# A change to a kernel

A Trainium2 kernel in raw Bass. Each change is traced through the code before it is run; then its result is given, and at the end why.

## The inputs

The reference program's inputs, by name, type and shape:

~~~text
x: float32 [2, 1024, 256]
ctx_768: float32 [2, 77, 192]
L0_attn_Wq: float32 [256, 256]
L0_attn_Wk: float32 [256, 256]
L0_attn_Wv: float32 [256, 256]
L0_attn_Wo: float32 [256, 256]
L0_attn_last_k_init: float32 [63, 16, 16]
L0_attn_last_v_init: float32 [63, 16, 16]
L0_xattn_w_q: float32 [256, 1024]
L0_xattn_w_k: float32 [192, 1024]
L0_xattn_w_v: float32 [192, 1024]
L0_xattn_w_out: float32 [1024, 256]
L0_xattn_b_out: float32 [256]
L0_ffn_shared_w1: float32 [256, 1024]
L0_ffn_shared_b1: float32 [1024]
L0_ffn_shared_w2: float32 [1024, 256]
L0_ffn_shared_b2: float32 [256]
L0_ffn_router_w: float32 [256, 8]
L0_ffn_router_b: float32 [8]
L0_ffn_exp_w1: float32 [8, 256, 1024]
L0_ffn_exp_b1: float32 [8, 1024]
L0_ffn_exp_w2: float32 [8, 1024, 256]
L0_ffn_exp_b2: float32 [8, 256]
~~~

## The kernel

This version passes the check below. Parts that the changes do not touch are left out, as marked.

~~~python
import numpy as np
import concourse.bass as bass
from concourse import mybir
from concourse.alu_op_type import AluOpType as ALU
ACT = mybir.ActivationFunctionType
AX = mybir.AxisListType
F32 = mybir.dt.float32
F32R = mybir.dt.float32r
BF16 = mybir.dt.bfloat16
I32 = mybir.dt.int32
U32 = mybir.dt.uint32
P = 128
# ... lines 13 to 15 left out
class Region:
    def __init__(self, nc, start, end):
        self.nc, self.at, self.end = nc, start, end
    def place(self, name, shape, dtype):
        size = int(np.prod(shape[1:])) * (2 if dtype == BF16 else 4)
        t = self.nc.alloc_sbuf_tensor_at(name, shape, dtype, offset=self.at)
        self.at += (size + 63) // 64 * 64
        assert self.at <= self.end, (name, self.at, self.end)
        return t
# ... lines 25 to 33 left out
def decoder_layer(nc, x, ctx, wq, wk, wv, wo, last_k, last_v, xq, xk, xv, xo, xb,
                  sw1, sb1, sw2, sb2, rw, rb, ew1, eb1, ew2, eb2, out):
    B, L, D = x.shape
    TOK = B * L
    NT = TOK // P
# ... lines 39 to 41 left out
    DC = D // P
    CK, CD = ctx.shape[1:]
# ... lines 44 to 46 left out
    HP = XA // P
# ... lines 48 to 50 left out
    E, _, FF = ew1.shape
    KF = FF // P
    BLOCKS = (2 * TOK) // P + E
    HROW = 32
    HG = H * HROW // P
    KW = P + W
    b1_rows = nc.dram_tensor("b1_rows", [3, E + 1, FF], BF16, kind="Internal").ap()
    b2_rows = nc.dram_tensor("b2_rows", [3, E + 2, D], BF16, kind="Internal").ap()
    slot_x = nc.dram_tensor("slot_x", [BLOCKS * P, D], F32, kind="Internal").ap()
    slot_y = nc.dram_tensor("slot_y", [BLOCKS * P, D], F32, kind="Internal").ap()
# ... lines 61 to 63 left out
    top = nc.sbuf_usable_end
    keep = Region(nc, base, base + 24 * 1024)
    X = keep.place("X", [P, NT, D], F32)
# ... lines 67 to 71 left out
    before = keep.place("before", [P, P], F32)
    rw_sb = keep.place("rw_sb", [P, DC, E], F32)
    rb_sb = keep.place("rb_sb", [1, E], F32)
    minus_half = keep.place("minus_half", [P, 1], F32)
    b_out = keep.place("b_out", [P, D], F32)
    zeros = keep.place("zeros", [P, D], F32)
    r1 = keep.at
    R1 = 48 * 1024
# ... lines 80 to 90 stand in the diff
    VWh = reg.place("VWh", [P, B, FC, D], F32R)
    VWl = reg.place("VWl", [P, B, FC, D], F32R)
    reg = Region(nc, r3, top)
# ... lines 94 to 99 left out
    qs = reg.place("qs", [P, H, 64], F32)
    ks = reg.place("ks", [P, H, 64], F32)
    r3b = reg.at
# ... lines 103 to 106 left out
    idle = Region(nc, r1 + 4 * WN, r2)
    qe = [idle.place(f"qe{i}", [P, H // 2, P], F32R) for i in range(2)]
    qo = [idle.place(f"qo{i}", [P, H // 2, P], F32R) for i in range(2)]
    kst = [idle.place(f"kst{i}", [P, H // 2, W + KW], F32R) for i in range(2)]
    V = [reg.place(f"V{i}", [P, H, HROW], F32) for i in range(2)]
    vprev = [reg.place(f"vprev{i}", [P, H, HROW], F32) for i in range(2)]
# ... lines 113 to 120 left out
    reg = Region(nc, r1, r2)
    wqT = reg.place("wqT", [P, HP, D], F32)
    xo_sb = reg.place("xo_sb", [P, HP, D], F32)
    KB = reg.place("KB", [P, B, HP, 2 * CK], F32)
# ... lines 125 to 128 left out
    reg = Region(nc, r3b, top)
    VZ = P + 2 * CK + P
    VB = reg.place("VB", [P, HP, B, VZ], F32)
    reg = Region(nc, r2, r3)
# ... lines 133 to 136 left out
    reg = Region(nc, r2 + 2 * 4 * B * DC * FL + 4 * B * FC * D, r3)
    bias1 = reg.place("bias1", [E + 1, FF], F32)
# ... lines 139 to 145 stand in the diff
    XN3c = reg.place("XN3c", [P, D], F32)
    xn2 = reg.place("xn2", [P, D], F32)
# ... lines 148 to 152 left out
    pth = reg.place("pth", [P, FC, P], F32R)
    ptl = reg.place("ptl", [P, FC, P], F32R)
# ... lines 155 to 170 stand in the diff
    run = [reg.place(f"run{i}", [P, NT, E], F32) for i in range(3)]
    pairs_i = reg.place("pairs_i", [1, 1], I32)
# ... lines 173 to 175 left out
    gate = reg.place("gate", [P, NT, 2], F32)
    destf = reg.place("destf", [P, 2, NT], F32)
    dest = reg.place("dest", [P, 2, NT], I32)
    iota8 = reg.place("iota8", [P, E], F32)
    iotab = reg.place("iotab", [1, BLOCKS], F32)
    counts = [reg.place(f"counts{i}", [P, E], F32) for i in range(4)]
    countsi = [reg.place(f"countsi{i}", [P, E], I32) for i in range(2)]
    owner8 = reg.place("owner8", [1, BLOCKS, E], F32)
    owner = [reg.place(f"owner{i}", [1, BLOCKS], F32) for i in range(2)]
# ... lines 185 to 192 stand in the diff
    rank_ps, total_ps = PQ[0][:, 0, 0:NT * E], PQ[0][:, 1, 0:NT * E]
    run0 = run[2][:, :, :]
    sems = {}
    def sem(name):
        sems[name] = nc.alloc_semaphore(name)
        return sems[name]
# ... lines 199 to 203 left out
    passed = sem("passed")
    def pass_waits(eng):
        eng.sem_inc(passed, 1)
    ld = {n: sem("ld_" + n) for n in ("x", "w4", "ctx", "last", "lastv", "xq", "xk", "xv", "xo", "bias",
# ... lines 208 to 213 stand in the diff
    wo_padded = sem("wo_padded")
    ks_hi, ks_lo, ks_dup = sem("ks_hi"), sem("ks_lo"), sem("ks_dup")
    a_names = ("ln", "xn", "xT", "xh", "xl", "qkv", "hi", "lo", "v", "qT", "qE", "qO", "kT",
               "kA", "kD", "pA", "pD", "S", "max", "exp", "tr", "ev0", "ev1", "pv", "rc", "rd", "rT", "rS", "on", "oh",
               "ol", "op", "x1")
    a = {n: sem("a_" + n) for n in a_names}
    a_vp = [sem("a_vp0"), sem("a_vp1")]
    a_k0 = sem("a_k0")
    c_names = ("ln", "xn", "xT", "xh", "xl", "S", "max", "sub", "exp", "sum", "rd", "nrm", "pT", "ph", "pl", "o",
               "x2", "bo", "ln3", "xn3", "x3c", "x3T", "x3", "lg", "lgc", "wh", "wl")
    c = {n: sem("c_" + n) for n in c_names}
    rt, rt_act, rt_pe, rt_idx, rt_done = (sem(n) for n in ("rt", "rt_act", "rt_pe", "rt_idx", "rt_done"))
    ld_raw, ld_raw_pool, w_split = sem("ld_raw"), sem("ld_raw_pool"), sem("w_split")
    zeroed, scattered, z_made = sem("zeroed"), sem("scattered"), sem("z_made")
    f_names = ("xT", "xh", "xl", "up", "act", "hT", "hh", "hl", "dn", "y")
    f = {n: sem("f_" + n) for n in f_names}
    f_x = [sem("f_x0"), sem("f_x1")]
    f_st = [sem("f_st0"), sem("f_st1")]
    g_y = [sem("g_y0"), sem("g_y1")]
    g_add, g_done, g_mid = sem("g_add"), sem("g_done"), sem("g_mid")
    credited = [*a.values(), *c.values(), *f.values(), *a_vp, *f_st]
    C = CREDIT
    block_ctx = nc.Block()
    block = block_ctx.__enter__()
# ... lines 238 to 242 left out
        return P if n < FC - 1 else FLAST
    @block.sync
# ... lines 245 to 251 stand in the diff
        for t, w, s in ((xk_sb, xk, "xk"), (xv_sb, xv, "xv")):
            sp.dma_start(t[:, 0, :], w[0:P, :]).then_inc(ld[s], 16)
            sp.dma_start(t[0:CD - P, 1, :], w[P:CD, :]).then_inc(ld[s], 16)
        sp.dma_start(xo_sb[:, :, :], xo.rearrange("(c p) n -> p c n", p=P)).then_inc(ld["xo"], 16)
        sp.dma_start(X[:, :, :], xf).then_inc(ld["x"], 16)
        sp.wait_ge(bias_split, 6)
        for r in range(3):
            sp.dma_start(b1_rows[r], bias1p[:, r, :]).then_inc(ld["brow"], 16)
            sp.dma_start(b2_rows[r], bias2p[:, r, :]).then_inc(ld["brow"], 16)
        sp.wait_ge(p_pe, CHUNKS)
        sp.dma_start(raw[:, 0:DC * FF].rearrange("p (c f) -> p c f", c=DC),
                     sw1.rearrange("(c p) f -> p c f", p=P)).then_inc(ld_raw, 16)
        sp.dma_start(raw[:, DC * FF:].rearrange("p (c n) -> p c n", c=KF),
                     sw2.rearrange("(c p) n -> p c n", p=P)).then_inc(ld_raw, 16)
        def prev_values(t, k):
# ... lines 267 to 273 stand in the diff
                src = V[1 - k % 2][W:P, :, :]
            for n in range(2):
                half = vprev[k % 2][n * W:(n + 1) * W, n:H:2, :]
                sp.dma_start(half, src[:, n:H:2, :]).then_inc(a_vp[k % 2], 16)
        with sp.Fori(0, B) as b:
            prev_values(b * TB, 0)
            prev_values(b * TB + 1, 1)
# ... lines 281 to 286 stand in the diff
            sp.dma_start(slot_tiles[bass.ds(t, 1)].rearrange("t p d -> p (t d)"), zeros[:, :]).then_inc(zeroed, 16)
        slot_out = slot_y.rearrange("(t p) d -> t p d", p=P)
        with sp.Fori(2 * NT, BLOCKS) as t:
            sp.dma_start(slot_out[bass.ds(t, 1)].rearrange("t p d -> p (t d)"), zeros[:, :]).then_inc(zeroed, 16)
        def raw_weights(e):
            sp.wait_ge(w_split, 2 * (e + 1))
            sp.dma_start(raw[:, 0:DC * FF].rearrange("p (c f) -> p c f", c=DC),
# ... lines 294 to 305 stand in the diff
        sp.wait_ge(c["x3c"], C + NT)
        with sp.Fori(0, NT // 2) as j:
# ... lines 308 to 313 stand in the diff
        def slots(i, par, on):
            if on[0]:
                sp.wait_ge(f["xT"], C + i - 1)
                sp.dma_start(xf_sb[par][:, :], slot_tiles[bass.ds(i - NT, 1)].rearrange("t p d -> p (t d)")).then_inc(f_x[par], 16)
            if on[2]:
                sp.wait_ge(f["y"], C + i - 1)
                sp.dma_start(slot_out[bass.ds(i - 2 - NT, 1)].rearrange("t p d -> p (t d)"), y_sb[par][:, :]).then_inc(f_st[par], 16)
        sweep(sp, NT, pairs, slots)
        sp.wait_ge(g_done, 16 * NT)
    @block.gpsimd
# ... lines 324 to 337 stand in the diff
            steps += 1
            ins.then_inc(made_steps, 1)
        pool.memset(zeros[:, :], 0.0).then_inc(z_made, 1)
        pool.wait_ge(z_made, 1)
        did(pool.memset(ident[:, :], 0.0))
        did(pool.memset(identb[:, :], 0.0))
        did(pool.memset(ones[:, :], 1.0))
        did(pool.memset(onesb[:, :], 1.0))
# ... lines 346 to 351 stand in the diff
        pool.wait_ge(made_steps, steps)
        for m in (ident, identb):
            did(pool.affine_select(out=m[:, :], in_=m[:, :], compare_op=ALU.not_equal, fill=1.0,
# ... lines 355 to 360 stand in the diff
            did(pool.affine_select(out=own, in_=own, compare_op=ALU.is_ge, fill=MASKED, base=0,
                                   pattern=[[-1, P]], channel_multiplier=1))
        did(pool.affine_select(out=prev, in_=prev, compare_op=ALU.is_ge, fill=MASKED, base=-1,
                               pattern=[[0, 2], [1, W]], channel_multiplier=-1))
        pool.wait_ge(made_steps, steps)
# ... lines 366 to 375 stand in the diff
        pool.wait_ge(ld["lastv"], 32)
        pool.wait_ge(ld["last"], 16)
        pool.sem_inc(made, 1)
        pool.wait_ge(ks_hi, 1)
        pool.tensor_copy(ks[0:W, :, 32:48], ks[0:W, :, 0:16]).then_inc(ks_dup, 1)
        pool.wait_ge(p_pe, CHUNKS)
# ... lines 382 to 407 stand in the diff
        pool.wait_ge(a["x1"], C + NT)
        pool.wait_ge(ld_raw, 32)
        def cross(i, par, on):
# ... lines 411 to 414 left out
            if on[1]:
                t = i - 1
                pool.wait_ge(c["xn"], C + t + 1)
                xt = X[:, bass.ds(t, 1), :].rearrange("p t d -> p (t d)")
                pool.tensor_tensor(xt, xt, b_out[:, :], ALU.add).then_inc(c["bo"], 1)
                part = bass.ds(t * (WN // NT), WN // NT)
                high, low = wts[:, 0, 0, part], wts[:, 0, 1, part]
                pool.tensor_copy(high, raw[:, part]).then_inc(c["wh"], 1)
                pool.wait_ge(c["wh"], C + t + 1)
                pool.tensor_tensor(low, raw[:, part], high.bitcast(F32), ALU.subtract).then_inc(c["wl"], 1)
            if on[1]:
                pool.wait_ge(c["rd"], C + t + 1)
                pr = prob2[1 - par][:, :, :]
                pool.tensor_tensor(pr, pr, den2[:, 1, :].unsqueeze(2).broadcast_to([P, XH, CK]), ALU.mult).then_inc(c["nrm"], 1)
# ... lines 429 to 431 left out
        pool.wait_ge(c["x2"], C + NT)
# ... lines 433 to 436 left out
        pool.iota(iotab[:, :], pattern=[[1, BLOCKS]], base=0, channel_multiplier=0,
                  allow_small_or_imprecise_dtypes=True).then_inc(rt_idx, 1)
        pool.wait_ge(rt_idx, 2)
        split_weights(1)
        pool.wait_ge(zeroed, 16 * (2 * BLOCKS - 2 * NT))
        pool.wait_ge(rt_done, 1)
        for t in range(NT):
# ... lines 444 to 456 stand in the diff
                pool.dma_start(raw[:, 0:DC * FF].rearrange("p (c f) -> p c f", c=DC),
                               ew1[g].rearrange("(c p) f -> p c f", p=P)).then_inc(ld_raw_pool, 16)
                pool.dma_start(raw[:, DC * FF:].rearrange("p (c n) -> p c n", c=KF),
                               ew2[g].rearrange("(c p) n -> p c n", p=P)).then_inc(ld_raw_pool, 16)
        pairs = pool.value_load(ends[0:1, E:E + 1], min_val=NT, max_val=BLOCKS // 2)
        pool.wait_ge(f_st[0], pairs * 16 + C)
# ... lines 463 to 474 stand in the diff
    BANKS = ((PQ[0][:, 0, :], 0, 6), (PQ[0][:, 1, :], 6, 12), (PQ[1][:, 0, :], 12, XH))
# ... lines 476 to 485 left out
    def tile_of(t):
        return X[:, bass.ds(t, 1), :].rearrange("p t d -> p (t d)")
# ... lines 488 to 504 left out
    def twice(keys):
        return keys.unsqueeze(2).broadcast_to([P, keys.shape[1], 2, W])
# ... lines 507 to 509 left out
    def _(pe):
        def begins(n):
            if n >= 4:
# ... lines 513 to 519 stand in the diff
            for n in range(3):
                for r in range(DC):
# ... lines 522 to 531 left out
        pe.wait_ge(ld["ctx"], 16)
# ... lines 533 to 544 left out
        pe.wait_ge(ld["xq"], 16)
# ... lines 546 to 554 left out
        for first, w_sb, s in ((CH_K, xk_sb, "xk"), (CH_V, xv_sb, "xv")):
            pe.wait_ge(ld[s], 32)
            for ch in range(2):
                ps = begins(first + ch)
                for p in range(4):
                    o = ps[:, p // 2, p % 2 * B * CK:(p % 2 + 1) * B * CK]
                    at = (4 * ch + p) * P
# ... lines 562 to 566 left out
        for n in range(8):
            b, ch, half = n // 4, n // 2 % 2, n % 2
            ps = begins(CH_A + n)
            for p in range(4):
                last = pe.matmul(ps[:, p // 2, p % 2 * 2 * CK:(p % 2 + 1) * 2 * CK],
                                 wqT[:, 4 * half + p, ch * P:(ch + 1) * P], KB[:, b, 4 * half + p, :],
                                 start=True, stop=True)
            last.then_inc(p_pe, 1)
        pe.wait_ge(ld["xo"], 16)
        pe.wait_ge(p_act, CH_V + 2)
        pe.wait_ge(p_dve, CH_V + 2)
        for n, (b, c0) in enumerate(VW_CH):
            ps = begins(CH_VW + n)
            for ch in range(c0, min(c0 + 4, FC)):
# ... lines 581 to 583 left out
                for p in over:
                    at = P + ch * P - 2 * CK * p
                    last = pe.matmul(o, VB[:, p, b, at:at + M], xo_sb[:, p, :],
                                     start=p == over[0], stop=p == over[-1])
# ... lines 588 to 594 stand in the diff
                    for s in ("qE", "qO", "kA", "kD"):
                        pe.wait_ge(a[s], C + i)
# ... lines 597 to 605 left out
                pe.matmul(ps[:, KW:2 * KW], qo[1 - par][:, u, :], kst[1 - par][:, u, 0:KW],
# ... lines 607 to 616 left out
            def output(w):
# ... lines 618 to 625 left out
                at = w % 8
# ... lines 627 to 633 left out
            for u in range(8):
# ... lines 635 to 648 left out
                if on[2] and u == 1:
                    pe.wait_ge(a["rd"], C + i - 1)
                    pe.wait_ge(a["x1"], C + i - 2)
# ... lines 652 to 688 left out
        pe.wait_ge(a["x1"], C + NT)
        def cross(i, par, on):
# ... lines 691 to 730 left out
            if on[3]:
# ... lines 732 to 736 left out
                for ch in range(DC):
                    last = pe.matmul(cross_l, x3t[:, ch, :], rw_sb[:, ch, :], start=False, stop=ch == 1)
                last.then_inc(c["lg"], 1)
            if on[2]:
                batch = bass.ds((i - 2) // TB, 1)
                pe.wait_ge(c["x2"], C + i - 2)
                for k, (c0, c1) in enumerate(TCH):
# ... lines 744 to 749 left out
        pe.wait_ge(ld["small"], 48)
# ... lines 751 to 754 left out
        def experts(routed):
            def body(i, par, on):
                def weights_of(block, rows):
                    if not routed:
                        return (lambda part, lo, n: wts[:, 0, part, lo:lo + n]), (lambda n, at: rows[0:3, at:at + n])
# ... lines 760 to 766 stand in the diff
                            lambda n, at: rows[0:3, bass.ds(stage * width + at, n)])
                if on[1]:
                    weight, bias = weights_of(i - 1, b1r)
# ... lines 770 to 773 left out
                    for n in range(2):
                        pe.matmul(ps[:, n, :], onesb[0:3, :], bias(512, n * 512), start=True, stop=False)
                    for ch in range(DC):
                        for part in range(2):
                            for n in range(2):
                                pe.matmul(ps[:, n, :], fxh[:, ch, :], weight(part, ch * FF + n * 512, 512), start=False, stop=False)
                        for n in range(2):
                            last = pe.matmul(ps[:, n, :], fxl[:, ch, :], weight(0, ch * FF + n * 512, 512), start=False, stop=ch == 1)
# ... lines 782 to 788 left out
                if on[2]:
                    weight, bias = weights_of(i - 2, b2r)
                    pe.wait_ge(f["hl"], C + (i - 1) * 2)
                    pe.wait_ge(f["y"], C + i - 2)
                    pe.matmul(down_y, onesb[0:3, :], bias(D, 0), start=True, stop=False)
                    for k in range(KF):
                        last = split_product(pe, down_y, (hth[:, k, :], htl[:, k, :]),
                                             [weight(part, DC * FF + k * D, D) for part in range(2)], False, k == KF - 1)
                    last.then_inc(f["dn"], 1)
# ... lines 798 to 805 left out
        pe.wait_ge(ld["b1r"], 32)
# ... lines 807 to 809 left out
        pairs = pe.value_load(ends[0:1, E:E + 1], min_val=NT, max_val=BLOCKS // 2)
        sweep(pe, NT, pairs, experts(True))
    @block.scalar
# ... lines 813 to 819 stand in the diff
            copy(WTh[:, ch, :], PQ[CH_WT + ch][:, :, :].rearrange("p a n -> p (a n)")[:, 0:3 * D]).then_inc(p_act, 1)
# ... lines 821 to 825 left out
        copy(kinit[:, 0:4, :], PQ[CH_KI % 4][:, 0, 0:4 * W].rearrange("p (a w) -> p a w", a=4)).then_inc(p_act, 1)
# ... lines 827 to 832 stand in the diff
                for q in range(2):
                    for r in range(2):
# ... lines 835 to 837 left out
                        if first == CH_K:
                            last = copy(KB[half, :, p, r * CK:(r + 1) * CK], src, XD ** -0.5)
                        else:
                            last = copy(VB[half, p, :, P + r * CK:P + (r + 1) * CK], src)
# ... lines 842 to 847 left out
        for n, (b, c0) in enumerate(VW_CH):
# ... lines 849 to 852 left out
            else:
                copy(VWh[:, b, c0, :], ps[:, 0, 0:D])
# ... lines 855 to 861 stand in the diff
                n, is_on, _ = unit(i, par, on, w)
                if is_on and w % 2:
# ... lines 864 to 877 left out
                if on[0] and u == 3:
# ... lines 879 to 881 left out
                    for m, at, scale in ((qs[:, :, 0:32], 0, DH ** -0.5), (ks[:, :, :], D, 1.0)):
# ... lines 883 to 886 left out
                    copy(V[par][:, :, 0:DH], self_qkv[:, 1, 0:D].rearrange("p (h d) -> p h d", h=H)).then_inc(a["v"], 1)
# ... lines 888 to 908 left out
        act.wait_ge(a["x1"], C + NT)
        def cross(i, par, on):
# ... lines 911 to 925 left out
            if on[1]:
# ... lines 927 to 930 left out
                for h in range(h0, h1):
                    last = nc.scalar.activation(prob2[1 - par][:, h, :], ps[:, h * CK:(h + 1) * CK], ACT.Exp,
                                                bias=negm2[:, h:h + 1], accum_out=den2[:, 0, h:h + 1])
# ... lines 934 to 940 left out
        def experts(routed):
            def body(i, par, on):
# ... lines 943 to 949 left out
                if on[2] and routed:
                    act.wait_ge(f["dn"], C + i - 1)
                    act.wait_ge(f_st[par], (i - par - 2 - NT) * 8 + C)
                    copy(y_sb[par][:, :], down_y).then_inc(f["y"], 1)
                if on[1]:
                    for n in range(2):
                        act.wait_ge(f["hT"], C + (i - 1) * 2 + n + 1)
                        copy(hth[:, 4 * n:4 * n + 4, :], down_t[:, n, :].rearrange("p (a n) -> p a n", a=4)).then_inc(f["hh"], 1)
# ... lines 958 to 960 left out
        pairs = act.value_load(ends[0:1, E:E + 1], min_val=NT, max_val=BLOCKS // 2)
        sweep(act, NT, pairs, experts(True))
        for t in range(NT):
            act.wait_ge(g_add, 2 * (t + 1))
            act.dma_start(of[:, t, :], X[:, t, :]).then_inc(g_done, 16)
    @block.vector
    def _(dve):
        def less_high(o, whole, high):
            return dve.tensor_tensor(o, whole, high.bitcast(F32), ALU.subtract)
        steps = 0
        def step(ins):
            nonlocal steps
# ... lines 973 to 980 stand in the diff
        dve.wait_ge(ld["bias"], 80)
        for whole, parts in ((bias1, bias1p), (bias2, bias2p)):
# ... lines 983 to 999 left out
        dve.tensor_copy(kinit[:, 4:8, :], PQ[CH_KI % 4][:, 1, 0:4 * W].rearrange("p (a w) -> p a w", a=4)).then_inc(p_dve, 1)
# ... lines 1001 to 1006 stand in the diff
                for q in range(2):
                    for r in range(2):
# ... lines 1009 to 1011 left out
                        if first == CH_K:
                            last = dve.tensor_scalar(KB[half, :, p, r * CK:(r + 1) * CK], src, XD ** -0.5, None, ALU.mult)
                        else:
                            last = dve.tensor_copy(VB[half, p, :, P + r * CK:P + (r + 1) * CK], src)
# ... lines 1016 to 1022 left out
        dve.wait_ge(ld["brow"], 96)
        for n, (b, c0) in enumerate(VW_CH):
# ... lines 1025 to 1033 left out
        def layer_norm_steps(o, tile, st, s, free):
# ... lines 1035 to 1037 left out
            def variance(t):
# ... lines 1039 to 1042 left out
                dve.tensor_scalar(st[:, 7:8], st[:, 7:8], EPS, None, ALU.add).then_inc(s, 1)
            def normalized(t):
                dve.wait_ge(s, C + t * 4 + 4)
                dve.wait_ge(free, C + t)
# ... lines 1047 to 1053 stand in the diff
                w = u - 2
                n, is_on, _ = unit(i, par, on, w)
# ... lines 1056 to 1059 left out
                if on[2] and u == 0:
# ... lines 1061 to 1064 left out
                    dve.tensor_copy(rden[:, :, :], den[:, par, :].unsqueeze(2).broadcast_to([P, H, HROW])).then_inc(a["rd"], 1)
# ... lines 1066 to 1068 left out
                if on[2] and u == 3:
                    dve.wait_ge(a["pv"], C + (i - 1) * 8)
                    dve.wait_ge(a["rS"], C + i - 1)
                    dve.tensor_tensor(o_sb[:, :, :], self_o, o_sb[:, :, :], ALU.mult).then_inc(a["on"], 1)
# ... lines 1073 to 1075 left out
                if on[0] and u == 3:
# ... lines 1077 to 1079 left out
                    less_high(ks[:, :, 16:32], self_qkv[:, 0, D:2 * D].rearrange("p (h d) -> p h d", h=H), ks[:, :, 0:16]).then_inc(a["lo"], 1)
# ... lines 1081 to 1086 left out
                if on[0] and u == 5:
                    dve.wait_ge(a["qT"], C + i + 1)
                    dve.tensor_copy(qo[par][64:P, :, :].rearrange("p (a c) n -> p a (c n)", a=2), self_qkv[64:P, :, :]).then_inc(a["qO"], 1)
                if on[1]:
                    n, _, _ = unit(i, par, on, u)
                    dve.wait_ge(a["S"], n + 1)
                    dve.tensor_reduce(negm[:, 1 - par, 2 * u:2 * u + 2], self_s[:, u % 2, 0:2 * KW].rearrange("p (n k) -> p n k", n=2),
                                      AX.X, ALU.max, negate=True).then_inc(a["max"], 1)
                if on[2] and u == 6:
                    dve.wait_ge(a["op"], C + i - 1)
                    xt = tile_of(i - 2)
                    dve.tensor_tensor(xt, self_m[:, 0:D], xt, ALU.add).then_inc(a["x1"], 1)
# ... lines 1099 to 1110 left out
        dve.wait_ge(a["x1"], C + NT)
        dve.wait_ge(ld["small"], 48)
        def cross(i, par, on):
            if on[3]:
# ... lines 1115 to 1118 left out
                dve.tensor_tensor(xt, cross_o, xt, ALU.add).then_inc(c["x2"], 1)
                dve.wait_ge(c["x2"], C + t + 1)
# ... lines 1121 to 1129 left out
            if on[3]:
                dve.wait_ge(c["xn3"], C + t + 1)
                dve.tensor_copy(XN3[:, bass.ds(t, 1), :].rearrange("p t d -> p (t d)"), XN3c[:, :]).then_inc(c["x3c"], 1)
            if on[1]:
                dve.wait_ge(c["exp"], C + (i - 1) * 2)
                for k, (ps, h0, h1) in enumerate(BANKS):
                    dve.wait_ge(c["S"], C + (i - 1) * 3 + k + 1)
                    dve.tensor_reduce(negm2[:, h0:h1], ps[:, 0:(h1 - h0) * CK].rearrange("p (h k) -> p h k", k=CK),
                                      AX.X, ALU.max, negate=True).then_inc(c["max"], 1)
                dve.wait_ge(c["max"], C + i * 3)
                dve.wait_ge(c["pT"], C + (i - 2) * 3)
                for ps, h0, h1 in BANKS[1:]:
                    dve.tensor_tensor(prob2[1 - par][:, h0:h1, :], ps[:, 0:(h1 - h0) * CK].rearrange("p (h k) -> p h k", k=CK),
                                      negm2[:, h0:h1].unsqueeze(2).broadcast_to([P, h1 - h0, CK]), ALU.add).then_inc(c["sub"], 1)
# ... lines 1144 to 1155 left out
            if on[1]:
# ... lines 1157 to 1159 left out
                dve.tensor_reduce(den2[:, 0, h1:XH], prob2[1 - par][:, h1:XH, :], AX.X, ALU.add).then_inc(c["sum"], 1)
                dve.wait_ge(c["sum"], C + i)
                dve.reciprocal(den2[:, 1, :], den2[:, 0, :]).then_inc(c["rd"], 1)
            if on[3]:
                dve.wait_ge(c["lg"], C + i - 2)
                dve.tensor_copy(logits[:, bass.ds(i - 3, 1), :].rearrange("p t e -> p (t e)"), cross_l).then_inc(c["lgc"], 1)
# ... lines 1166 to 1169 left out
        def route(ins):
            nonlocal done
            done += 1
            ins.then_inc(rt, 1)
            dve.wait_ge(rt, done)
# ... lines 1175 to 1215 left out
        route(dve.tensor_scalar(countsi[1][:, :], countsi[0][:, :], P.bit_length() - 1, None, ALU.arith_shift_right))
        route(dve.tensor_copy(counts[3][:, :], countsi[1][:, :]))
        route(dve.tensor_copy(counts[0][:, :], counts[3][:, :]))
        at, span = 0, 1
        while span < E:
            dve.tensor_copy(counts[1 - at][:, 0:span], counts[at][:, 0:span])
            route(dve.tensor_tensor(counts[1 - at][:, span:E], counts[at][:, span:E], counts[at][:, 0:E - span], ALU.add))
            at, span = 1 - at, span * 2
        end, first = counts[at][:, :], counts[2][:, :]
        route(dve.tensor_tensor(first, end, counts[3][:, :], ALU.subtract))
        route(dve.tensor_scalar(first, first, float(P), None, ALU.mult))
        route(dve.tensor_tensor(dest8, run[src][:, :, :], run0, ALU.subtract))
        route(dve.tensor_tensor(dest8, rank_ps.rearrange("p (t e) -> p t e", e=E), dest8, ALU.add))
        route(dve.tensor_tensor(dest8, dest8, first.unsqueeze(1).broadcast_to([P, NT, E]), ALU.add))
        for k, hot in enumerate((hot0, hot1)):
            route(dve.tensor_tensor(hot, hot, dest8, ALU.mult))
            route(dve.tensor_reduce(destf[:, k, :], hot, AX.X, ALU.add))
        route(dve.tensor_copy(dest[:, :, :], destf[:, :, :]))
        route(dve.tensor_tensor(owner8[:, :, :], iotab[:, :].unsqueeze(2).broadcast_to([1, BLOCKS, E]),
                                end[0:1, :].unsqueeze(1).broadcast_to([1, BLOCKS, E]), ALU.is_ge))
# ... lines 1236 to 1242 stand in the diff
        route(dve.tensor_scalar(pairs_i[:, :], ends[0:1, E:E + 1], 1, None, ALU.arith_shift_right))
        dve.tensor_copy(ends[0:1, E:E + 1], pairs_i[:, :]).then_inc(rt_done, 1)
        def experts(routed):
            def body(i, par, on):
# ... lines 1247 to 1249 left out
                if on[2] and not routed:
                    dve.wait_ge(f["dn"], C + i - 1)
                    xt = tile_of(i - 2)
                    dve.tensor_tensor(xt, down_y, xt, ALU.add).then_inc(f["y"], 1)
                if on[1]:
                    for n in range(2):
                        dve.wait_ge(f["hh"], C + (i - 1) * 2 + n + 1)
                        less_high(htl[:, 4 * n:4 * n + 4, :], down_t[:, n, :].rearrange("p (a n) -> p a n", a=4),
                                  hth[:, 4 * n:4 * n + 4, :]).then_inc(f["hl"], 1)
            return body
        sweep(dve, 0, NT // 2, experts(False))
        dve.wait_ge(rt_done, 1)
        pairs = dve.value_load(ends[0:1, E:E + 1], min_val=NT, max_val=BLOCKS // 2)
# ... lines 1263 to 1271 stand in the diff
        'L0_xattn_b_out', 'L0_ffn_shared_w1', 'L0_ffn_shared_b1', 'L0_ffn_shared_w2', 'L0_ffn_shared_b2',
        'L0_ffn_router_w', 'L0_ffn_router_b', 'L0_ffn_exp_w1', 'L0_ffn_exp_b1', 'L0_ffn_exp_w2',
        'L0_ffn_exp_b2']
_OUTS = [((2, 1024, 256), 'float32')]
def kernel(**inputs):
# ... lines 1277 to 1286 left out
    for i, (shape, dtype) in enumerate(_OUTS):
# ... lines 1288 to 1292 left out
~~~

## The check

Each version is built for the chip and then run in the instruction-level simulator with its race detector on. The run must end, and the outputs must be finite and agree with the reference within bounds. A version can fail by a data race, a semaphore race, a deadlock, NaN or inf, wrong values, a read of memory that it has not written, or a refusal by the build. The simulator fills memory that was never written with NaN and refuses most reads of bytes that still belong to an earlier tile. The race detector takes semaphore waits and drains, with what follows from them, as order. Queue order serves between TensorE's matmuls and transposes, except in the row-tile case below; on another engine it does not order a compute instruction's write after an earlier compute instruction's read, whatever the distance. It also counts as data races, when nothing orders them, two engines on one PSUM bank and 32-partition quadrant, reads included; two matmuls from different row tiles of one tiling mode into one bank and quadrant; and two Pool instructions in which different Q7 cores both read or both write the same 16 partitions, the cores being counted from each operand's start partition. A wait on an engine's compute instruction covers its earlier compute instructions. Most reads of SBUF or PSUM bytes last written under another tensor's name are refused, padding included.

## Change 1, to the kernel above

~~~diff
--- before.py
+++ after.py
@@ -80,11 +80,13 @@
     r2 = r1 + R1
     R2 = 157 * 512
     r3 = r2 + R2
+    PLACES = 3
     WN = 2 * KF * D
     reg = Region(nc, r1, r3)
     raw = reg.place("raw", [P, WN], F32)
-    wts = reg.place("wts", [P, 2, 2, WN], F32R)
-    after_wts = reg.at
+    wts = reg.place("wts", [P, PLACES, 2, WN], F32R)
+    hth = reg.place("hth", [P, KF, P], F32R)
+    htl = reg.place("htl", [P, KF, P], F32R)
     reg = Region(nc, r2, r3)
     Ah = reg.place("Ah", [P, B, DC, FL], F32R)
     Al = reg.place("Al", [P, B, DC, FL], F32R)
@@ -139,7 +141,8 @@
     bias1p = reg.place("bias1p", [E + 1, 3, FF], BF16)
     bias2 = reg.place("bias2", [E + 2, D], F32)
     bias2p = reg.place("bias2p", [E + 2, 3, D], BF16)
-    reg = Region(nc, r3, top)
+    top2 = (top - 2 * (E + 1) * FF) // 64 * 64
+    reg = Region(nc, r3, top2)
     XN3 = reg.place("XN3", [P, NT, D], F32)
     r3c = reg.at
     logits = reg.place("logits", [P, NT, E], F32)
@@ -155,16 +158,13 @@
     x3t = reg.place("x3t", [P, DC, P], F32)
     stats2 = reg.place("stats2", [P, 16], F32)
     stats3 = reg.place("stats3", [P, 16], F32)
-    reg = Region(nc, after_wts, r3)
-    b1r = reg.place("b1r", [3, (E + 1) * FF], BF16)
-    reg = Region(nc, r3c + NT * E * 4, top)
+    b1r = Region(nc, top2, top).place("b1r", [3, (E + 1) * FF], BF16)
+    reg = Region(nc, r3c + NT * E * 4, top2)
     b2r = reg.place("b2r", [3, (E + 2) * D], BF16)
     xf_sb = [reg.place(f"xf{i}", [P, D], F32) for i in range(2)]
     fxh = reg.place("fxh", [P, DC, P], F32R)
     fxl = reg.place("fxl", [P, DC, P], F32R)
     hact = reg.place("hact", [P, FF], F32)
-    hth = reg.place("hth", [P, KF, P], F32R)
-    htl = reg.place("htl", [P, KF, P], F32R)
     y_sb = [reg.place(f"y{i}", [P, D], F32) for i in range(2)]
     e8 = [reg.place(f"e8_{i}", [P, NT, E], F32) for i in range(6)]
     s16 = [reg.place(f"s16_{i}", [P, NT], F32) for i in range(4)]
@@ -185,8 +185,8 @@
     stage_of = reg.place("stage_of", [1, BLOCKS], I32)
     place_of = reg.place("place_of", [1, BLOCKS], I32)
     ends = reg.place("ends", [1, E + 1], I32)
-    ya = [reg.place(f"ya{i}", [P, D], F32) for i in range(2)]
-    yb = [reg.place(f"yb{i}", [P, D], F32) for i in range(2)]
+    ya = Region(nc, r3, r3c).place("ya", [P, NT, D], F32)
+    yb = Region(nc, r1, r1 + 4 * WN).place("yb", [P, NT, D], F32)
     PQ = [nc.alloc_psum_tensor(f"PQ{i}", [P, 2, 512], F32) for i in range(4)]
     RT_SHIFTED, RT_SEL = 2, 10
     sel = e8[4][:, :, :]
@@ -208,6 +208,8 @@
                                       "small", "brow", "b1r")}
     made = sem("made")
     made_steps = sem("made_steps")
+    v_made = sem("v_made")
+    kv_made = sem("kv_made")
     p_pe, p_act, p_dve = sem("p_pe"), sem("p_act"), sem("p_dve")
     p_steps = sem("p_steps")
     bias_split = sem("bias_split")
@@ -245,7 +247,7 @@
     def _(sp):
         for n, w in enumerate((wq, wk, wv, wo)):
             sp.dma_start(w4[:, n, :, :], w.rearrange("(c p) i -> p c i", p=P)).then_inc(ld["w4"], 16)
-        sp.wait_ge(made_steps, 9)
+        sp.wait_ge(made_steps, 10)
         sp.dma_start(lastk[1:W, :, :], last_k).then_inc(ld["last"], 16)
         sp.dma_start(ctx_sb[:, :, :], ctx.rearrange("b k d -> k b d")).then_inc(ld["ctx"], 16)
         sp.dma_start(xq_sb[:, :, :], xq.rearrange("(c p) n -> p c n", p=P)).then_inc(ld["xq"], 16)
@@ -267,7 +269,8 @@
             sp.wait_ge(a["pv"], C + 8 * t - 8)
             pass_waits(sp)
             if k == 0:
-                sp.wait_ge(made, 9)
+                sp.wait_ge(made, 3)
+                sp.wait_ge(v_made, 6)
                 src = vinit[W:P, :, :]
             else:
                 sp.wait_ge(a["v"], C + t)
@@ -281,6 +284,9 @@
             with sp.Fori(1, TB // 2) as j:
                 prev_values(b * TB + j * 2, 2)
                 prev_values(b * TB + j * 2 + 1, 3)
+        sp.wait_ge(a["x1"], C + NT)
+        sp.wait_ge(ld["brow"], 16 * 6)
+        sp.dma_start(b1r[:, :], b1_rows.rearrange("r e f -> r (e f)")).then_inc(ld["b1r"], 16)
         sp.wait_ge(z_made, 1)
         slot_tiles = slot_x.rearrange("(t p) d -> t p d", p=P)
         with sp.Fori(0, BLOCKS) as t:
@@ -294,12 +300,9 @@
                          ew1[e].rearrange("(c p) f -> p c f", p=P)).then_inc(ld_raw, 16)
             sp.dma_start(raw[:, DC * FF:].rearrange("p (c n) -> p c n", c=KF),
                          ew2[e].rearrange("(c p) n -> p c n", p=P)).then_inc(ld_raw, 16)
-        sp.wait_ge(c["x2"], C + NT)
-        sp.wait_ge(ld["brow"], 16 * 6)
-        sp.dma_start(b1r[:, :], b1_rows.rearrange("r e f -> r (e f)")).then_inc(ld["b1r"], 16)
+        raw_weights(0)
         sp.wait_ge(c["lgc"], C + NT)
         sp.dma_start(b2r[:, :], b2_rows.rearrange("r e f -> r (e f)")).then_inc(ld["b1r"], 16)
-        raw_weights(0)
         def load_shared(i, par):
             sp.wait_ge(f["xT"], C + i - 1)
             sp.dma_start(xf_sb[par][:, :], XN3[:, bass.ds(i, 1), :].rearrange("p t d -> p (t d)")).then_inc(f_x[par], 16)
@@ -308,6 +311,7 @@
             load_shared(j * 2, 0)
             load_shared(j * 2 + 1, 1)
         raw_weights(1)
+        raw_weights(2)
         sp.wait_ge(scattered, 16 * 2 * NT)
         sp.wait_ge(rt_done, 1)
         pairs = sp.value_load(ends[0:1, E:E + 1], min_val=NT, max_val=BLOCKS // 2)
@@ -324,14 +328,6 @@
     def _(pool):
         for s in credited:
             pool.sem_inc(s, C)
-        pool.dma_start(bias1[0:1, :], sb1.rearrange("(o n) -> o n", o=1)).then_inc(ld["bias"], 16)
-        pool.dma_start(bias1[1:E + 1, :], eb1).then_inc(ld["bias"], 16)
-        pool.dma_start(bias2[0:1, :], sb2.rearrange("(o n) -> o n", o=1)).then_inc(ld["bias"], 16)
-        pool.dma_start(bias2[1:E + 1, :], eb2).then_inc(ld["bias"], 16)
-        pool.dma_start(bias2[E + 1:E + 2, :], xb.rearrange("(o n) -> o n", o=1)).then_inc(ld["bias"], 16)
-        pool.dma_start(rw_sb[:, :, :], rw.rearrange("(c p) e -> p c e", p=P)).then_inc(ld["small"], 16)
-        pool.dma_start(rb_sb[:, :], rb.rearrange("(o n) -> o n", o=1)).then_inc(ld["small"], 16)
-        pool.dma_start(b_out[:, :], xb.rearrange("(o n) -> o n", o=1).broadcast_to([P, D])).then_inc(ld["small"], 16)
         steps = 0
         def did(ins):
             nonlocal steps
@@ -346,6 +342,8 @@
         did(pool.memset(before[:, :], 1.0))
         did(pool.memset(minus_half[:, :], -0.5))
         did(pool.memset(window[:, :], 0.0))
+        did(pool.memset(qs[:, :, :], 0.0))
+        did(pool.memset(ks[:, :, :], 0.0))
         did(pool.memset(lastk[:, :, :], 0.0))
         did(pool.memset(vinit[:, :, :], 0.0))
         did(pool.memset(wo_pad[:, :, :, :], 0.0))
@@ -355,6 +353,14 @@
                                    base=0, pattern=[[-1, P]], channel_multiplier=1))
         did(pool.affine_select(out=before[:, :], in_=before[:, :], compare_op=ALU.is_gt, fill=0.0,
                                base=0, pattern=[[1, P]], channel_multiplier=-1))
+        pool.dma_start(bias1[0:1, :], sb1.rearrange("(o n) -> o n", o=1)).then_inc(ld["bias"], 16)
+        pool.dma_start(bias1[1:E + 1, :], eb1).then_inc(ld["bias"], 16)
+        pool.dma_start(bias2[0:1, :], sb2.rearrange("(o n) -> o n", o=1)).then_inc(ld["bias"], 16)
+        pool.dma_start(bias2[1:E + 1, :], eb2).then_inc(ld["bias"], 16)
+        pool.dma_start(bias2[E + 1:E + 2, :], xb.rearrange("(o n) -> o n", o=1)).then_inc(ld["bias"], 16)
+        pool.dma_start(rw_sb[:, :, :], rw.rearrange("(c p) e -> p c e", p=P)).then_inc(ld["small"], 16)
+        pool.dma_start(rb_sb[:, :], rb.rearrange("(o n) -> o n", o=1)).then_inc(ld["small"], 16)
+        pool.dma_start(b_out[:, :], xb.rearrange("(o n) -> o n", o=1).broadcast_to([P, D])).then_inc(ld["small"], 16)
         owns = window[:, 0:P], window[:, P + 2 * W:]
         prev = window[:, P:P + 2 * W].rearrange("p (n w) -> p n w", n=2)
         for own in owns:
@@ -366,10 +372,6 @@
         for own in owns:
             did(pool.affine_select(out=own, in_=own, compare_op=ALU.is_ge, fill=MASKED, base=W - 1,
                                    pattern=[[1, P]], channel_multiplier=-1))
-        did(pool.memset(qs[:, :, :], 0.0))
-        did(pool.memset(ks[:, :, :], 0.0))
-        did(pool.memset(KB[:, :, :, :], 0.0))
-        did(pool.memset(VB[:, :, :, :], 0.0))
         pool.wait_ge(made_steps, steps)
         pool.dma_start(vinit[1:W, :, 0:DH], last_v).then_inc(ld["lastv"], 16)
         pool.dma_start(vinit[W + 1:P, :, 0:DH], last_v).then_inc(ld["lastv"], 16)
@@ -382,26 +384,18 @@
         pool.wait_ge(p_act, CHUNKS)
         pool.wait_ge(ks_dup, 1)
         for i in range(2):
-            pool.memset(V[i][:, :, :], 0.0).then_inc(made, 1)
-        for i in range(2):
-            pool.wait_ge(made, 3 + 2 * i)
             pool.memset(qe[i][64:P, :, :].bitcast(F32), 0.0).then_inc(made, 1)
-            pool.wait_ge(made, 4 + 2 * i)
-            pool.memset(qo[i][0:64, :, :].bitcast(F32), 0.0).then_inc(made, 1)
-        pool.wait_ge(made, 7)
-        for i in range(2):
-            pool.memset(vprev[i][:, :, :], 0.0).then_inc(made, 1)
         def inverse_deviation(st, s, t):
             pool.wait_ge(s, C + t * 4 + 3)
             pool.tensor_tensor(st[:, 8:9], st[:, 7:8], minus_half[:, :], ALU.pow).then_inc(s, 1)
         with pool.Fori(0, NT) as t:
             inverse_deviation(stats, a["ln"], t)
         def split_weights(g):
-            if g <= 2:
+            if g <= PLACES:
                 pool.wait_ge(ld_raw, 32 * (g + 1))
             else:
-                pool.wait_ge(ld_raw_pool, 32 * (g - 2))
-            high, low = wts[:, g % 2, 0, :], wts[:, g % 2, 1, :]
+                pool.wait_ge(ld_raw_pool, 32 * (g - PLACES))
+            high, low = wts[:, g % PLACES, 0, :], wts[:, g % PLACES, 1, :]
             pool.tensor_copy(high, raw[:, :]).then_inc(w_split, 1)
             pool.wait_ge(w_split, 2 * g + 1)
             pool.tensor_tensor(low, raw[:, :], high.bitcast(F32), ALU.subtract).then_inc(w_split, 1)
@@ -444,13 +438,14 @@
             for k in range(2):
                 pool.indirect_dma_start(slot_x, bass.IndirectOffsetOnAxis(dest[:, k, t:t + 1], 0),
                                         XN3[:, t, :], None).then_inc(scattered, 16)
-        for g in range(2, E + 1):
-            if g == 2:
-                pool.wait_ge(f["dn"], C + NT)
-            else:
-                e = pool.value_load(ends[0:1, g - 3:g - 2], min_val=0, max_val=BLOCKS)
+        split_weights(2)
+        for g in range(PLACES, E + 1):
+            if g > PLACES:
+                e = pool.value_load(ends[0:1, g - PLACES - 1:g - PLACES], min_val=0, max_val=BLOCKS)
                 pool.wait_ge(f["dn"], e + (C + NT))
                 pass_waits(pool)
+            else:
+                pool.wait_ge(f["dn"], C + NT)
             split_weights(g)
             if g < E:
                 pool.wait_ge(w_split, 2 * (g + 1))
@@ -463,12 +458,9 @@
         pool.wait_ge(f_st[1], pairs * 16 + C)
         pass_waits(pool)
         for t in range(NT):
-            if t >= 2:
-                pool.wait_ge(g_add, 2 * (t - 1))
-            pool.indirect_dma_start(ya[t % 2][:, :], None, slot_y,
-                                    bass.IndirectOffsetOnAxis(dest[:, 0, t:t + 1], 0)).then_inc(g_y[t % 2], 16)
-            pool.indirect_dma_start(yb[t % 2][:, :], None, slot_y,
-                                    bass.IndirectOffsetOnAxis(dest[:, 1, t:t + 1], 0)).then_inc(g_y[t % 2], 16)
+            for k, y in enumerate((ya, yb)):
+                pool.indirect_dma_start(y[:, t, :], None, slot_y,
+                                        bass.IndirectOffsetOnAxis(dest[:, k, t:t + 1], 0)).then_inc(g_y[t % 2], 16)
     self_qkv, self_s, self_t = PQ[0], PQ[1], PQ[2]
     self_o = PQ[3][:, 0, :].rearrange("p (g n) -> p g n", g=HG)
     self_m = PQ[3][:, 1, :]
@@ -513,7 +505,7 @@
                 pe.wait_ge(p_act, n - 3)
                 pe.wait_ge(p_dve, n - 3)
             return PQ[n % 4]
-        pe.wait_ge(made, 1)
+        pe.wait_ge(made_steps, 15)
         pe.wait_ge(ld["w4"], 64)
         for ch in range(DC):
             ps = begins(CH_WT + ch)
@@ -588,7 +580,8 @@
             last.then_inc(p_pe, 1)
         pe.wait_ge(p_act, CHUNKS)
         pe.wait_ge(p_dve, CHUNKS)
-        pe.wait_ge(made, 9)
+        pe.wait_ge(made, 3)
+        pe.wait_ge(v_made, 6)
         def self_attention(i, par, on, starts=0):
             def scores(u):
                 if u == 0:
@@ -760,7 +753,7 @@
                     width = FF if rows is b1r else D
                     at_block = bass.ds(block - NT, 1)
                     stage = pe.value_load(stage_of[0:1, at_block], min_val=1, max_val=E)
-                    place = pe.value_load(place_of[0:1, at_block], min_val=0, max_val=1)
+                    place = pe.value_load(place_of[0:1, at_block], min_val=0, max_val=PLACES - 1)
                     if rows is b1r:
                         pe.wait_ge(w_split, stage * 2 + 2)
                     return (lambda part, lo, n: wts[:, bass.ds(place, 1), part, lo:lo + n].rearrange("p o n -> p (o n)"),
@@ -813,7 +806,8 @@
     def _(act):
         def copy(o, i, scale=1.0):
             return nc.scalar.activation(o, i, ACT.Copy, scale=scale)
-        act.wait_ge(made, 1)
+        act.wait_ge(made_steps, 15)
+        act.wait_ge(ld["last"], 16)
         copy(ks[0:W, :, 0:16].bitcast(F32R), lastk[:, :, :]).then_inc(ks_hi, 1)
         for ch in range(DC):
             act.wait_ge(p_pe, CH_WT + ch + 1)
@@ -827,6 +821,7 @@
         for ch in range(2):
             act.wait_ge(p_pe, CH_WQ + ch + 1)
             copy(wqT[:, 4 * ch:4 * ch + 2, :], PQ[(CH_WQ + ch) % 4][:, 0, :].rearrange("p (a d) -> p a d", a=2)).then_inc(p_act, 1)
+        act.wait_ge(kv_made, 2)
         for first in (CH_K, CH_V):
             for ch in range(2):
                 act.wait_ge(p_pe, first + ch + 1)
@@ -855,7 +850,8 @@
                 last = copy(VWh[0:FLAST, b, c0 + 1, :], ps[0:FLAST, 0, D:2 * D])
             last.then_inc(p_act, 1)
         act.wait_ge(p_pe, CHUNKS)
-        act.wait_ge(made, 9)
+        act.wait_ge(made, 3)
+        act.wait_ge(v_made, 6)
         def self_attention(i, par, on, starts=0):
             for u in range(8):
                 w = u - 2
@@ -973,8 +969,10 @@
             steps += 1
             ins.then_inc(p_steps, 1)
             dve.wait_ge(p_steps, steps)
+        dve.memset(KB[:, :, :, :], 0.0).then_inc(kv_made, 1)
+        dve.memset(VB[:, :, :, :], 0.0).then_inc(kv_made, 1)
         dve.wait_ge(ld["w4"], 64)
-        dve.wait_ge(made_steps, 10)
+        dve.wait_ge(made_steps, 12)
         dve.tensor_copy(wo_pad[:, :, :, 0:DH], w4[:, 3, :, :].rearrange("p c (h d) -> p c h d", h=H)).then_inc(wo_padded, 1)
         dve.wait_ge(ks_hi, 1)
         less_high(ks[0:W, :, 16:32], lastk[:, :, :], ks[0:W, :, 0:16]).then_inc(ks_lo, 1)
@@ -1001,6 +999,7 @@
         for ch in range(2):
             dve.wait_ge(p_pe, CH_WQ + ch + 1)
             dve.tensor_copy(wqT[:, 4 * ch + 2:4 * ch + 4, :], PQ[(CH_WQ + ch) % 4][:, 1, :].rearrange("p (a d) -> p a d", a=2)).then_inc(p_dve, 1)
+        dve.wait_ge(kv_made, 2)
         for first in (CH_K, CH_V):
             for ch in range(2):
                 dve.wait_ge(p_pe, first + ch + 1)
@@ -1047,7 +1046,12 @@
                 return dve.tensor_scalar(o, tile(t), st[:, 6:7], st[:, 8:9], ALU.subtract, ALU.mult)
             return moments, variance, normalized
         dve.wait_ge(p_pe, CHUNKS)
-        dve.wait_ge(made, 9)
+        for i in range(2):
+            dve.memset(V[i][:, :, :], 0.0).then_inc(v_made, 1)
+            dve.memset(vprev[i][:, :, :], 0.0).then_inc(v_made, 1)
+            dve.memset(qo[i][0:64, :, :].bitcast(F32), 0.0).then_inc(v_made, 1)
+        dve.wait_ge(made, 3)
+        dve.wait_ge(v_made, 6)
         dve.wait_ge(ld["x"], 16)
         def self_attention(i, par, on, starts=0):
             for u in range(8):
@@ -1236,7 +1240,13 @@
         route(dve.tensor_reduce(owner[0][:, :], owner8[:, :, :], AX.X, ALU.add))
         route(dve.tensor_scalar(owner[0][:, :], owner[0][:, :], float(E - 1), 1.0, ALU.min, ALU.add))
         route(dve.tensor_copy(stage_of[:, :], owner[0][:, :]))
-        route(dve.tensor_scalar(place_of[:, :], stage_of[:, :], 1, None, ALU.bitwise_and))
+        assert PLACES == 3 and all(g * 11 // 32 == g // 3 for g in range(E + 1))
+        route(dve.tensor_scalar(owner[1][:, :], owner[0][:, :], 11.0, None, ALU.mult))
+        route(dve.tensor_copy(place_of[:, :], owner[1][:, :]))
+        route(dve.tensor_scalar(place_of[:, :], place_of[:, :], 5, None, ALU.arith_shift_right))
+        route(dve.tensor_copy(owner[1][:, :], place_of[:, :]))
+        route(dve.scalar_tensor_tensor(owner[1][:, :], owner[1][:, :], -3.0, owner[0][:, :], ALU.mult, ALU.add))
+        route(dve.tensor_copy(place_of[:, :], owner[1][:, :]))
         route(dve.tensor_copy(ends[0:1, 0:E], end[0:1, :]))
         route(dve.tensor_scalar(owner[1][0:1, 0:1], end[0:1, E - 1:E], 1.0, None, ALU.add))
         route(dve.tensor_copy(ends[0:1, E:E + 1], owner[1][0:1, 0:1]))
@@ -1263,9 +1273,9 @@
         sweep(dve, NT, pairs, experts(True))
         for t in range(NT):
             dve.wait_ge(g_y[t % 2], 32 * (t // 2 + 1))
-            dve.scalar_tensor_tensor(X[:, t, :], ya[t % 2][:, :], gate[:, t, 0:1], X[:, t, :], ALU.mult, ALU.add).then_inc(g_add, 1)
+            dve.scalar_tensor_tensor(X[:, t, :], ya[:, t, :], gate[:, t, 0:1], X[:, t, :], ALU.mult, ALU.add).then_inc(g_add, 1)
             dve.wait_ge(g_add, 2 * t + 1)
-            dve.scalar_tensor_tensor(X[:, t, :], yb[t % 2][:, :], gate[:, t, 1:2], X[:, t, :], ALU.mult, ALU.add).then_inc(g_add, 1)
+            dve.scalar_tensor_tensor(X[:, t, :], yb[:, t, :], gate[:, t, 1:2], X[:, t, :], ALU.mult, ALU.add).then_inc(g_add, 1)
     block_ctx.__exit__(None, None, None)
 _INS = ['x', 'ctx_768', 'L0_attn_Wq', 'L0_attn_Wk', 'L0_attn_Wv', 'L0_attn_Wo', 'L0_attn_last_k_init',
         'L0_attn_last_v_init', 'L0_xattn_w_q', 'L0_xattn_w_k', 'L0_xattn_w_v', 'L0_xattn_w_out',
~~~

### Trace

1. Hunks in order.
- `wts` gets three places; `hth`, `htl` move behind it (r1..r3).
- `top2` splits off room for `b1r`; the r3 regions end there.
- `ya` becomes [P, NT, D] over `XN3`; `yb` the same over `raw`.
- New semaphores `v_made`, `kv_made`; counts on `made` and `made_steps` change.
- SP: `b1r` load moves before the zero stores, `raw_weights(0)` moves up, `raw_weights(2)` is added.
- Pool: bias DMAs move; memsets of `qs`, `ks` move; `KB`, `VB`, `V`, `vprev`, `qo` go to DVE; splits cycle over 3 places; the gather loop loses its `g_add` wait.
- PE/ACT/DVE: new waits, `place_of` modulo 3, final adds index `ya[:, t, :]`, `yb[:, t, :]`.

2. Space r1..r3. The `VWh`/`Ah` sizes fit R2 = 80384 with D = 256, B = 2, FC = 10, FL = 1232. With KF = 8, WN = 4096. `raw` 16384 + `wts` 3·2·4096·4 = 98304 + `hth`, `htl` 8192 = 122880 against 49152 + 80384 = 129536: 6656 spare. `yb` is 16·256·4 = 16384 = 4·WN, exact. The total above r3 cannot be formed, since `base` and several placements are left out.

3. Do the `made_steps` counts match? Order: ident 1, identb 2, ones 3, onesb 4, before 5, minus_half 6, window 7, qs 8, ks 9, lastk 10, vinit 11, wo_pad 12, three affine selects to 15. SP's 10 covers `lastk`; DVE's 12 covers `wo_pad`; PE and ACT's 15 covers the identities and `ks`. ACT reads `lastk` after `ld["last"]` 16. These agree.

4. `made`: `sem_inc` gives 1, the two `qe` memsets give 3. `v_made`: three memsets for each of two i, so 6. SP, PE, ACT and DVE wait for both. The first `vprev` DMA follows `v_made` 6, and `vinit` follows `ld["lastv"]` through `made`.

5. Does losing the waits around `qe` bring back the Pool core conflict? `qe[i][64:P]` starts at partition 64, so its core 0 writes 64 to 79, unlike a full-height instruction. Both `qe` memsets share that start. Before them, `wait_ge(made_steps, steps)` retires the full-height selects, and the `ks` copy writes only 0 to 63. After them, `inverse_deviation` waits `a["ln"]` at C+3, which DVE raises only after `dve.wait_ge(made, 3)`. Ordered both ways.

6. `KB` and `VB` zeros: DVE increments `kv_made` twice, and ACT and DVE wait 2 before the K/V copies. `V` and `qo` alias `VB` and the later part of the r1 region; DVE writes them after `p_pe` CHUNKS, which covers the PE reads of `VB` and `KB`. ACT's last printed chunk copies write `VWh`, which is elsewhere.

7. Weight ring. `raw_weights(e)` waits 2(e+1) splits and loads stage e+1; `raw_weights(2)` waits 6, brings `ld_raw` to 128, and `split_weights(3)` waits 32·4 = 128. At g = 3 Pool waits `f["dn"]` C+16 (shared place 0 finished), then loads `ew1[3]`; g = 4 waits `ld_raw_pool` 32 and `ends[0]`, the end of stage 1, which held place 1. At g = 8 it waits `ends[4]`, stage 5, place 2. No cycle: from stage 3 on, the place waits on stage s−3, and each load into `raw` waits on the split before it, so every wait points back. SP blocks at `raw_weights(2)` until Pool's `split_weights(2)`, which follows the scatters and does not need SP past `raw_weights(1)`. The `w_split` increments of stage 0 are in left-out lines.

8. `place_of`: stage 8 gives 88 >> 5 = 2, then 8 − 6 = 2; stage 5 gives 55 >> 5 = 1, then 2; stage 3 gives 33 >> 5 = 1, then 0. The values are right, each op is followed by `route`'s wait, and 11·8 is exact in fp32.

9. Moved lifetimes. `b1r` at the top waits `a["x1"]` C+NT and `brow` 96; later cross buffers end at `top2`. `hth` lies over `VWl`, whose PE reads precede the expert `f["up"]` chain. `iota8` and `iotab` now sit about 8 KiB lower and are written after `c["x2"]` C+NT; by the printed sizes that is about 21 KiB past r3c, likely inside `ptl`, dead by then. Left-out placements prevent an exact sum.

10. Is `ya` over `XN3` safe? The scatter reads are covered by SP's `scattered` wait, then `f_st`, then Pool. The shared loads reach Pool through `f_x`, PE and `f_st`. `yb` over `raw`: Pool itself has no `w_split` wait after the split at g = E; the order comes through PE's stage-8 wait, `f["y"]` and `f_st`, provided stage 8 has a block. Every byte of both tiles that is read is gathered first under its new name.

11. Which increments can meet `dve.wait_ge(g_y[t % 2], 32 * (t // 2 + 1))`? The old loop held gather t until `g_add` reached 2(t−1): gather 2 waited for 2, so tile 0 had been consumed and `g_y[0]` stood at 32. The new loop issues 32 indirect DMAs with no wait. Tiles 0, 2, 4, ..., 14 all add to `g_y[0]`, 32 each, up to 256.

12. At t = 0 the threshold is 32. Partial engine increments of `ya[:, 0]`, `ya[:, 2]` and other DMAs in flight can meet it while `yb[:, 0]` is still landing. At t = 6 the threshold of 128 can similarly include tiles 8 and beyond. Only t = 14 and t = 15, at 256, wait for every increment of their semaphore.

13. Could the single Pool queue order those completions? The Trainium skill's DMA page says that two DMAs in flight sharing one semaphore let a threshold pass before the earlier has landed, that the 16 engines finish independently, and asks for one semaphore per in-flight slot. So queue order does not close it. Separate tile columns remove the buffer reuse that `g_add` guarded, but not the sharing of the counter.

14. Consequence: DVE may read `ya[:, 0, :]` or `yb[:, 0, :]` while its gather is unfinished, a data race as well. The direct fault is the wait itself, met by different sets of increments.

15. Weighing: the counts, ring, place arithmetic and aliases hold on the printed lines. The unsummed r3 region is a smaller risk of a build refusal. The `g_y` waits from t = 0 lack unique increments on every schedule that issues the gathers ahead. The forecast is a semaphore race, with a data race on `ya`/`yb` as the next possibility.

Verdict before the run: it fails with a semaphore race (chance of passing: 17 in 100).

### Result

The version failed with a semaphore race.

~~~text
SemaphoreRace: DVE (I-8488) waits for semaphore $215 g_y0 >= 32, which can be met by Pool (I-947) (incremented it to 16), Pool (I-950) (incremented it to 32) and also by Pool (I-983) (incremented it to 112), Pool (I-986) (incremented it to 128): on hardware the wait may pass after either.
~~~

## Trying a fix

Steps 11 and 12 found it. DVE I-8488 is the t = 0 wait on `g_y0` for 32; Pool I-947 and I-950 are tile 0's gathers, and I-983 and I-986, at 112 and 128, are by count tile 6's. Each tile in flight needs its own semaphore.

~~~diff
--- before.py
+++ after.py
@@ -232,5 +232,5 @@
     f_x = [sem("f_x0"), sem("f_x1")]
     f_st = [sem("f_st0"), sem("f_st1")]
-    g_y = [sem("g_y0"), sem("g_y1")]
+    g_y = [sem(f"g_y{i}") for i in range(NT)]
     g_add, g_done, g_mid = sem("g_add"), sem("g_done"), sem("g_mid")
     credited = [*a.values(), *c.values(), *f.values(), *a_vp, *f_st]
@@ -461,5 +461,5 @@
             for k, y in enumerate((ya, yb)):
                 pool.indirect_dma_start(y[:, t, :], None, slot_y,
-                                        bass.IndirectOffsetOnAxis(dest[:, k, t:t + 1], 0)).then_inc(g_y[t % 2], 16)
+                                        bass.IndirectOffsetOnAxis(dest[:, k, t:t + 1], 0)).then_inc(g_y[t], 16)
     self_qkv, self_s, self_t = PQ[0], PQ[1], PQ[2]
     self_o = PQ[3][:, 0, :].rearrange("p (g n) -> p g n", g=HG)
@@ -1273,5 +1273,5 @@
         sweep(dve, NT, pairs, experts(True))
         for t in range(NT):
-            dve.wait_ge(g_y[t % 2], 32 * (t // 2 + 1))
+            dve.wait_ge(g_y[t], 32)
             dve.scalar_tensor_tensor(X[:, t, :], ya[:, t, :], gate[:, t, 0:1], X[:, t, :], ALU.mult, ALU.add).then_inc(g_add, 1)
             dve.wait_ge(g_add, 2 * t + 1)
~~~

Each `g_y[t]` receives exactly two increments of 16, so 32 means that both gathers of tile t have landed, whatever later ones do. All gathers can still be in flight together. The patch needs 14 more semaphores; from number 215 there is likely room below 256. The other risk is a data race that this message hid, chiefly `yb` over `raw`, whose order rests on stage 8 having a block. Both look smaller than the fault removed. Chance of passing: 83 in 100.

The patched version passed the check.

The run confirms, for the simulator, that two increments of 16 per `g_y[t]` close the race; the patched version was not run on a chip. The patch cures the fault and gives up 14 semaphores, no overlap; the room for them was a guess. "Each tile in flight needs its own semaphore" is too strong: waiting for 256 on both old semaphores would do too. For the input of this check, no other place needed mending.

## Why change 1 failed

A wait must not be open to increments that are ordered neither after it nor after those it counts. Before the change, `pool.wait_ge(g_add, 2 * (t - 1))` gave that order: gather 2 followed the use of tile 0. On a chip the early wait could pass with data still in flight; the Trainium skill's DMA page reports stale partitions from this on trn2. This kernel on a chip: not run.

The trace in hindsight. Steps 11 to 13 decided it, and they hold. Recounted, 8 even tiles times 32 is 256, and only t = 14 and 15 need every increment. Step 12 illustrated with tile 2; the message names increments that fit tile 6, with the same cause.

Step 14's data race on `ya`/`yb` is absent from the patched version, since each wait there needs both gathers. That pass also settles, for the simulator and this input, the r3 space left open in steps 2 and 9. Step 10's proviso about stage 8 having a block remains open for other routings. Steps 2, 6, 7 and 9 rested partly on left-out lines; FC and FL in step 2 were inferred, and step 9's `ptl` placement was a guess. Step 1 says too much with "the r3 regions end there": only the two regions that the diff edits end at `top2`, while the earlier `Region(nc, r3, top)` and `Region(nc, r3b, top)` still reach `top`.

To carry over. When a change drops the wait that throttled DMAs because each now has its own buffer, check whether they still share a semaphore: a threshold below the final total can then be met by a later DMA's increments, unless something else orders them after the wait or after the increments it counts.
